# A change to a kernel

A Trainium2 kernel in raw Bass. Each change is traced through the code before it is run; then its result is given, and at the end why.

## The inputs

From the reference program:

~~~python
kernel_name = 'mk_conv_attn_hybrid_d2_conv_nchw256_r2_df0b41'
~~~

The reference program's inputs, by name, type and shape:

~~~text
x: float32 [4, 128, 32, 32]
L0_conv_wK: float32 [128, 128, 1, 1]
L0_conv_wQ: float32 [128, 128, 2, 2]
L0_conv_wV: float32 [128, 128, 2, 2]
L0_conv_q_w: float32 [128, 128]
L0_conv_q_b: float32 [128]
L0_conv_k_w: float32 [64, 128]
L0_conv_k_b: float32 [64]
L0_conv_v_w: float32 [64, 128]
L0_conv_v_b: float32 [64]
L0_conv_ln_g: float32 [128]
L0_conv_ln_b: float32 [128]
L0_conv_o_w: float32 [128, 128]
L0_conv_o_b: float32 [128]
L1_attn_W_q: float32 [128, 64]
L1_attn_W_k: float32 [128, 64]
L1_attn_W_v: float32 [128, 64]
L1_attn_W_o: float32 [64, 128]
L1_attn_b_o: float32 [128]
L1_ffn_router_w: float32 [8, 128]
L1_ffn_w1: float32 [8, 341, 128]
L1_ffn_w2: float32 [8, 128, 341]
L1_ffn_w3: float32 [8, 341, 128]
~~~

## The kernel

This version passes the check below. Parts that the changes do not touch are left out, as marked.

~~~python
from contextlib import ExitStack
import concourse.bass as bass
from concourse import mybir
F32 = mybir.dt.float32
F32R = mybir.dt.float32r
I32 = mybir.dt.int32
ALU = mybir.AluOpType
ACT = mybir.ActivationFunctionType
AX = mybir.AxisListType
P = 128
B, C, HW = 4, 128, 1024
NT = HW // P
HEADS, HD, KEYS = 4, 32, 256
U = 64
E, H = 8, 341
HC = 114
CHUNKS = 3
HALF_B = 2
TT = HALF_B * NT
HALF_TOK = TT * P
NB = 8
NC = 4
SLOT_TILES = -(-(2 * HALF_TOK // P + E - 1) // NB) * NB
TURNS = SLOT_TILES // NB
SLOTS = SLOT_TILES * P
ROW = C + 2
Y_ROWS = 2 * HALF_TOK + SLOTS
CONV_SCALE = float(HD) ** -0.5
TOK_SCALE = float(U) ** -0.5
GROUP = 4
DISPATCH_FROM = 10
MAGIC = 0x5F3759DF
BIG = -3.0e38
CUT = 512
NEWTON = 3
SLOTS_OF_STEP = 3
PRE = "xn - kT0 kT1 qv0 qv1 Q0 Q1 V K"
EARLY = "cs0 - - cs1 - ca0 - ca1 c0 c1 o0 o1 t0 t1 - ts0 - ts1 - ta0 - ta1"
MID = "l0 l1 v0 v1 q0 k0 k1 q1"
POST = "ps0 - - ps1 - pa0 - pa1+pc r0 r1 g0 g1"
ROUTE = "ra rb rc rank rd re rf"
def units(text, b):
    return [[(u, b) for u in slot.split("+") if u != "-"] for slot in text.split()]
def overlay(base, *others):
    slots = base + [[] for _ in range(max(at + len(more) for at, more in others) - len(base))]
    for at, more in others:
        for i, slot in enumerate(more):
            slots[at + i] = slots[at + i] + slot
    return slots
AT = 1
WEIGHTS = [[(u, e)] for u in ("wa", "wb", "wc") for e in range(E)]
PHASES = [
    ("conv", 0, overlay(WEIGHTS, (3, units(PRE, 1))), []),
    ("conv", 1, overlay(units(PRE, 2), (AT, units(EARLY, 0))), []),
    ("conv", 2, overlay(units(MID, 0), (AT, units(EARLY, 1))), []),
    ("tok", 0, overlay(units(PRE, 3), (AT, units(EARLY, 2))), []),
    ("conv", 3, overlay(units(MID, 1), (AT, units(POST, 0))), []),
    ("tok", 1, overlay(units(MID, 2), (AT, units(EARLY, 3))), []),
    ("tok", 2, overlay(units(MID, 3), (AT, units(POST, 1)), (14, units(ROUTE, 0))), []),
    ("tok", 3, overlay([], (AT, units(POST.replace("+pc", ""), 2))), []),
]
FIRST = units(PRE, 0)
LAST = overlay(units("ps0+ps1 - - pa0+pa1+pc - r0 r1 g0 g1 ra rb rc rank rd re rf", 3), (2, units("pc", 2)))
LAST = [[(u, b if u[0] != "r" or u in ("r0", "r1") else 1) for u, b in slot] for slot in LAST]
STEPS = NT * len(PHASES)
def flat(slots):
    return [f for slot in slots for f in slot]
LAST_UNITS = flat(LAST)
FILLERS = flat(FIRST) + [f for _, _, inner, behind in PHASES for f in flat(inner + behind)] + LAST_UNITS
BANKED = [f for f in FILLERS if f[0] in "kT0 kT1 qv0 qv1 Q0 Q1 K V c0 c1 o0 o1 t0 t1 l0 l1 q0 q1 k0 k1 v0 v1 r0 r1 g0 g1 wa wb wc rank".split()]
NORMS = [f for f in FILLERS if f[0] in ("cs1", "ts1", "ps1")]
CONV_SET = [0, 1, 0, 0]
TOK_SET = [0, 0, 1, 0]
def build(nc, a, out):
    ctx = ExitStack()
    with ctx:
        def sb(name, shape, dt=F32):
            return ctx.enter_context(nc.sbuf_tensor(name, shape, dt))
        def ps(name, shape, dt=F32):
            return ctx.enter_context(nc.psum_tensor(name, shape, dt))
        def sem(name):
            return ctx.enter_context(nc.semaphore(name))
        ident = sb("ident", [P, P])
        ones = sb("ones", [P, P])
        spare = sb("spare", [P, 2])
        before = sb("before", [P, P])
        groups = sb("groups", [P, P])
        rev = sb("rev", [P, TT, E])
        tile_no = sb("tile_no", [P, SLOT_TILES, E])
        router_in = sb("router_in", [E, C])
        rows_in = sb("rows_in", [1, 3, P])
        q_b = sb("q_b", [P, 1])
        k_b = sb("k_b", [P, 1])
        ln_g = sb("ln_g", [P, 1])
        ln_b = sb("ln_b", [P, 1])
        wK_T = sb("wK_T", [P, C])
        wQV_T = sb("wQV_T", [P, 4, 2, C])
        q_wT = sb("q_wT", [P, P])
        k_wT = sb("k_wT", [P, P])
        v_wT = sb("v_wT", [P, P])
        o_wT = sb("o_wT", [P, P])
        o_wTg = sb("o_wTg", [P, P])
        Wq2 = sb("Wq2", [P, P])
        Wk2 = sb("Wk2", [P, P])
        Wv2 = sb("Wv2", [P, P])
        Wo2 = sb("Wo2", [P, C])
        router_T = sb("router_T", [P, P])
        v_b_rows = sb("v_b_rows", [P, P])
        o_b_rows = sb("o_b_rows", [P, P])
        b_o_rows = sb("b_o_rows", [P, P])
        w13_T = sb("w13_T", [P, E, 2 * H])
        w2_T = sb("w2_T", [P, E, CHUNKS * C])
        x = sb("x", [P, B, HW])
        chan = sb("chan", [P, B, 2, 6])
        chan_mv = sb("chan_mv", [P, B, 2])
        grp = sb("grp", [P, B, 2])
        dev = sb("dev", [P, B])
        gvar = sb("gvar", [P, 8])
        operandT = sb("operandT", [P, HW])
        wK_in, qw_in, kw_in, vw_in, ow_in = (operandT[:, k * P:(k + 1) * P] for k in range(5))
        qvT = sb("qvT", [P, 2, 2, C])
        Qhi = sb("Qhi", [P, HW], F32R)
        Qlo = sb("Qlo", [P, HW], F32R)
        Khi = sb("Khi", [P, HEADS, KEYS], F32R)
        Klo = sb("Klo", [P, HEADS, KEYS], F32R)
        QS = [sb("QS", [P, HW], F32R)[:, :], Qhi[:, :]]
        KH = [sb("KH", [P, HW], F32R)[:, :], Qlo[:, :]]
        KL = [sb("KL", [P, HW], F32R)[:, :], Khi[:, :, :].rearrange("p h k -> p (h k)")]
        heads = lambda t: t.rearrange("p (h k) -> p h k", h=HEADS)
        late = sb("late", [P, 6 * HW])
        QH_, QL_ = [Qhi[:, :], QS[0]], [Qlo[:, :], KH[0]]
        KH_, KL_ = [Khi[:, :, :], heads(KL[0])], [Klo[:, :, :], heads(sb("Klo2", [P, HW], F32R)[:, :])]
        V4 = sb("V4", [P, 2, 2, P])
        Vt = sb("Vt", [P, 2, NT, U])
        shared = sb("shared", [P, 4 * HW])
        probs = shared[:, 0:2 * HW].rearrange("p (i n) -> p i n", i=2)
        probsT = shared[:, 2 * HW:4 * HW].rearrange("p (i n) -> p i n", i=2)
        outT = sb("outT", [P, 2, P])
        piece = lambda i: late[:, i * HW:(i + 1) * HW].rearrange("p (i c) -> p i c", i=NT)
        w1stage = late[:, 3 * HW:3 * HW + CHUNKS * E * C].rearrange("p (c e n) -> p c e n", c=CHUNKS, e=E)
        normed = piece(0)
        conv_out = [piece(1), piece(2)]
        tok = [piece(3), piece(4), piece(5)]
        lnb_rep = sb("lnb_rep", [P, P])
        pixels = sb("pixels", [P, HW])
        xn_b = x_new = pixels
        taps = sb("taps", [P, 4, 256])
        wQ_in, wV_in = (taps[:, 2 * k:2 * k + 2, :].rearrange("p t n -> p (t n)") for k in range(2))
        t1 = sb("t1", [P, B * NT, C])
        w3stage = t1[:, 0:CHUNKS * E, :].rearrange("p (c e) n -> p c e n", c=CHUNKS)
        rows_both = sb("rows_both", [P, 2 * TT * ROW])
        rows = [rows_both[:, k * TT * ROW:(k + 1) * TT * ROW].rearrange("p (i c) -> p i c", i=TT) for k in range(2)]
        w2stage = rows_both[:, 0:E * H].rearrange("p (e h) -> p e h", e=E)
        logits = sb("logits", [P, 2 * TT, E])
        stats = sb("stats", [P, NT, 6])
        mv = sb("mv", [P, NT, 2])
        rs_v = sb("rs_v", [P, NT])
        rs_a = sb("rs_a", [P, NT])
        rs_y = sb("rs_y", [P, NT])
        minus_half = sb("minus_half", [P, NT])
        rs_i = sb("rs_i", [P, NT], I32)
        rowmax = sb("rowmax", [P, 2, HEADS])
        negmax = sb("negmax", [P, 2, HEADS])
        rowsum = sb("rowsum", [P, 4, HEADS])
        rowinv = sb("rowinv", [P, 4, HEADS])
        r8 = {n: sb("r_" + n, [P, TT, E]) for n in ("eq", "w", "oh1", "oh2", "l2", "ex", "a", "c0", "c1", "rank", "tmp")}
        r1 = {n: sb("r1_" + n, [P, TT]) for n in ("m1", "m2", "mw", "z", "e2", "p1", "p2", "g1", "g2", "s", "pos")}
        pos_i = sb("pos_i", [P, 2, 2, TT], I32)
        cnt = sb("cnt", [P, E])
        cnt_i = sb("cnt_i", [P, E], I32)
        cum = [sb(f"cum{k}", [P, E]) for k in range(2)]
        tile_cmp = sb("tile_cmp", [P, SLOT_TILES, E])
        tile_sum = sb("tile_sum", [P, SLOT_TILES])
        tile_expert = sb("tile_expert", [P, 2, SLOT_TILES], I32)
        empty = w13_T[:, :, :].rearrange("p e h -> p (e h)")[:, 0:SLOT_TILES * ROW].rearrange("p (k c) -> p k c", c=ROW)
        def carve(base, at, n, width):
            return base[:, at:at + n * width].rearrange("p (i n) -> p i n", i=n), at + n * width
        xs = sb("xs", [P, NB, ROW])
        hid, at = carve(late, 0, NC, CHUNKS * HC)
        y12, at = carve(late, at, 2, 4 * 2 * C)
        y12 = y12.rearrange("p i (t n) -> p i t n", t=4)
        res = x[:, 0, :].rearrange("p (i n) -> p i n", i=2)
        assert at <= SLOT_TILES * ROW
        hidT, at = carve(shared, 0, NC, CHUNKS * P)
        act_h, at = carve(shared, at, NC, H)
        xsT, at = carve(shared, at, NC, P)
        ys, at = carve(shared, at, NC, C)
        assert at <= 4 * HW
        slots = [nc.dram_tensor(f"slots{h}", [SLOTS, ROW], F32).ap() for h in range(2)]
        y_rows = [nc.dram_tensor(f"y_rows{h}", [Y_ROWS, C], F32).ap() for h in range(2)]
        S = [ps(f"S{i}", [P, HW]) for i in range(2)]
        OM, PO, TA, TB = (ps(n, [P, 512]) for n in ("OM", "PO", "TA", "TB"))
        names = """x_in w_in const_z const_set pad_z wt_done wt_used bias_done bias_used
            gn_pe gn_dve w1_in w3_in w2stage_in small_in rows_in dve_pre
            scores_done neg_ready exp_done pt_done ptA_copied ptB_copied pv_done ot_copied post_done post_used
            dve_step fill_done fill_copied0 fill_copied1 xn_ready taps_ready hi_done x_added lo_ready norm_stats norm_step norm_rstd normed_ready
            tok_ready rows_set
            r_exp_in r_exp r_cnt_in route_done pool_step init_z init_done dispatched0 dispatched1
            xs_in0 xs_in1 xs_in2 xs_in3 xs_in4 xs_in5 xs_in6 xs_in7 xsT_pe xsT_act h_pe silu_done hid_ready hT_pe hT_dve y_pe ys_ready
            ys_out0 ys_out1 ys_out2 ys_out3 ys_out4 ys_out5 ys_out6 ys_out7
            y12_in0 y12_in1 sum_step sum_ready fin_pe fin_act out_done0 out_done1""".split()
        s = {n: sem(n) for n in names}
        xs_in = [s[f"xs_in{k}"] for k in range(NB)]
        ys_out = [s[f"ys_out{k}"] for k in range(NB)]
        y12_in = [s[f"y12_in{k}"] for k in range(2)]
        N_W = 21
        SMALL_T = [
            (wK_in[:, :], wK_T[:, :]),
            *[(wQ_in[:, tap:C * 4:4], wQV_T[:, tap, 0, :]) for tap in range(4)],
            *[(wV_in[:, tap:C * 4:4], wQV_T[:, tap, 1, :]) for tap in range(4)],
            (qw_in[:, :], q_wT[:, :]), (kw_in[:, :], k_wT[:, :]), (vw_in[:, :], v_wT[:, :]), (ow_in[:, :], o_wT[:, :]),
        ]
        SMALL_BANK = [OM, PO, TA, TB]
        BANKS = [TA, TB]
        out_r = out.rearrange("b c h w -> c b (h w)")
        block = ctx.enter_context(nc.Block())
        def tile(i):
            return slice(i * P, (i + 1) * P)
        def wait_if(eng, semaphore, value):
            if not (isinstance(value, int) and value <= 0):
                eng.wait_ge(semaphore, value)
        def nth(f):
            return BANKED.index(f) + 1
        def banked_before(f):
            return sum(g in BANKED for g in FILLERS[:FILLERS.index(f)])
        def before_it(f, *names):
            return sum(g[0] in names for g in FILLERS[:FILLERS.index(f)])
        def bank_of(f):
            return 1 if f in LAST_UNITS else BANKED.index(f) % 2
        def turn_of(f):
            return sum(bank_of(g) == bank_of(f) for g in BANKED[:BANKED.index(f) + 1])
        def wait_copied(eng, *fs):
            for f in fs:
                eng.wait_ge(s[f"fill_copied{bank_of(f)}"], turn_of(f))
        def norm_of(f):
            return NORMS.index(({"c": "cs1", "l": "ts1", "r": "ps1"}.get(f[0][0]) if f[0][1] in "01" else f[0][0] + "s1", f[1]))
        def normed_of(f):
            if f[0][0] in "ctlo" and f[1] == 2:
                return pixels[:, :].rearrange("p (i c) -> p i c", i=NT)
            return {len(NORMS) - 2: taps[:, :, :].rearrange("p t n -> p (t n)").rearrange("p (i c) -> p i c", i=NT),
                    len(NORMS) - 1: pixels[:, :].rearrange("p (i c) -> p i c", i=NT)}.get(norm_of(f), normed)
# ... lines 242 to 247 left out
                    def slot(i):
                        n = SLOTS_OF_STEP * j + i
                        for f in inner[n] if n < len(inner) else []:
                            fill(*f)
                        if n == SLOTS_OF_STEP * NT - 1:
                            for f in flat(behind):
                                fill(*f)
                    step(NT * p + j, slot)
            tail()
        def phase_of(g):
            return PHASES[g // NT][0], PHASES[g // NT][1], g % NT
        OFFSET = {"B": 0, "T": 1, "D": -2, "C": -1}
        def schedule(eng, half, stages, fill):
            def step(q, k, i=None):
                for name, stage in stages:
                    d = OFFSET[name]
                    if i is not None and not 0 <= i + d < SLOT_TILES:
                        continue
                    qq = q + (k + d) // NB
                    stage(qq * NB + (k + d) % NB, qq, (k + d) % NB)
# ... lines 268 to 299 left out
                def load(i, q, k):
                    wait_if(sp, ys_out[k], q * 16)
                    row = bass.ds(i * P, P) if not isinstance(i, int) else slice(i * P, i * P + P)
                    sp.dma_start(xs[:, k, :], slots[half][row, :]).then_inc(xs_in[k], 16)
# ... lines 304 to 327 left out
        def _(pool):
# ... lines 329 to 358 left out
            def dispatch(half, j):
                pool.indirect_dma_start(
                    slots[half], bass.IndirectOffsetOnAxis(pos_i[:, half, j % 2, j // 2:j // 2 + 1], 0),
                    rows[j % 2][:, j // 2, :], None).then_inc(s[f"dispatched{j // (2 * NT)}"], 16)
            def scatter(half, k):
                pool.indirect_dma_start(
                    y_rows[half], bass.IndirectOffsetOnAxis(xs[:, k, C:C + 1].bitcast(I32), 0),
                    ys[:, k % NC, :], None).then_inc(ys_out[k], 16)
# ... lines 367 to 385 left out
            for f in FILLERS:
                fill(*f)
                if f == ("rf", 0):
                    pool.wait_ge(s["init_done"], 32)
                    pool.wait_ge(s["rows_set"], 2 * HALF_B)
# ... lines 391 to 414 left out
        def _(act):
# ... lines 416 to 456 left out
            def probs_copy(g):
                act.wait_ge(s["pt_done"], g + 1)
                wait_if(act, s["pv_done"], g - 1)
                act.activation(probsT[:, g % 2, CUT:HW], S[g % 2][:, CUT:HW], ACT.Copy).then_inc(s["ptB_copied"], 1)
            def out_copy(g):
                act.wait_ge(s["pv_done"], g + 1)
                wait_if(act, s["post_done"], g - 1)
                act.activation(outT[:, g % 2, :], OM[:, 0:P], ACT.Copy).then_inc(s["ot_copied"], 1)
# ... lines 465 to 477 left out
            def tail():
                out_copy(STEPS - 1)
            def fill(u, b):
                f = (u, b)
                if f == ("wa", 0):
                    act.wait_ge(s["init_done"], 32)
                if f in BANKED and u not in ("V", "wc", "o0", "o1", "g0", "g1", "rank"):
                    act.wait_ge(s["fill_done"], nth(f))
                bank = BANKS[bank_of(f)] if f in BANKED else None
# ... lines 487 to 489 left out
                T = TOK_SET[b] if b < B else 0
# ... lines 491 to 525 left out
                elif u == "pc":
# ... lines 527 to 530 left out
                    for k in range(2):
                        act.activation(rows[k][:, i:i + NT, 0:C], normed_of(f), ACT.Copy).then_inc(s["rows_set"], 1)
                elif u == "rb":
                    act.wait_ge(s["r_exp_in"], b + 1)
                    act.activation(r8["ex"][:, :, :], r8["ex"][:, :, :], ACT.Exp).then_inc(s["r_exp"], 1)
            act.wait_ge(s["w_in"], 16 * N_W)
            run_phases(step, fill, tail)
            def x_copy(n, q, k):
                act.wait_ge(s["xsT_pe"], n + 1)
                wait_if(act, s["h_pe"], n - (NC - 1))
                act.activation(xsT[:, k % NC, :], OM[:, 0:P], ACT.Copy).then_inc(s["xsT_act"], 1)
            def silu(n, q, k):
                act.wait_ge(s["h_pe"], n + 1)
                wait_if(act, s["hid_ready"], n - (NC - 1))
                act.activation(act_h[:, k % NC, :], S[k % 2][:, 0:H], ACT.Silu).then_inc(s["silu_done"], 1)
            def gate(n, q, k):
                act.wait_ge(s["y_pe"], n + 1)
                wait_if(act, ys_out[(k - NC) % NB], (q + (k - NC) // NB + 1) * 16)
                act.activation(ys[:, k % NC, :], PO[:, 0:P], ACT.Copy, scale=xs[:, k, C + 1:C + 2]).then_inc(s["ys_ready"], 1)
# ... lines 550 to 557 left out
        def _(dve):
            class Steps:
                def __init__(self, semaphore, base):
                    self.semaphore, self.base, self.n = semaphore, base, 0
                def __call__(self, ins):
                    ins.then_inc(self.semaphore, 1)
                    self.n += 1
                    dve.wait_ge(self.semaphore, self.base + self.n)
            def rsqrt(link, y, v, n, eps):
                h, t = rs_v[:, 0:n], rs_a[:, 0:n]
                link(nc.vector.tensor_scalar(h, v, eps, None, ALU.add))
                link(nc.vector.tensor_scalar(rs_i[:, 0:n], h.bitcast(I32), 1, None, ALU.logical_shift_right))
                link(nc.vector.tensor_scalar(y.bitcast(I32), rs_i[:, 0:n], -1.0, float(MAGIC), ALU.mult, ALU.add))
                for _ in range(NEWTON):
                    link(nc.vector.tensor_tensor(t, y, y, ALU.mult))
                    link(nc.vector.scalar_tensor_tensor(out=t, in0=t, scalar=-0.5, in1=h, op0=ALU.mult, op1=ALU.mult))
                    link(nc.vector.scalar_tensor_tensor(out=y, in0=t, scalar=1.5, in1=y, op0=ALU.add, op1=ALU.mult))
# ... lines 575 to 612 left out
            def row_max(g):
                kind, b, j = phase_of(g)
                dve.wait_ge(s["scores_done"], g + 1)
                wait_if(dve, s["exp_done"], g - 1)
                n = HEADS if kind == "conv" else 1
                link(nc.vector.tensor_reduce(rowmax[:, g % 2, 0:n], S[g % 2][:, :].rearrange("p (h k) -> p h k", h=n),
                                             AX.X, ALU.max))
                nc.vector.tensor_scalar(negmax[:, g % 2, 0:n], rowmax[:, g % 2, 0:n],
                                        -(CONV_SCALE if kind == "conv" else TOK_SCALE), None, ALU.mult).then_inc(s["neg_ready"], 1)
            def probs_copy(g):
                dve.wait_ge(s["pt_done"], g + 1)
                wait_if(dve, s["pv_done"], g - 1)
                nc.vector.tensor_copy(probsT[:, g % 2, 0:CUT], S[g % 2][:, 0:CUT]).then_inc(s["ptA_copied"], 1)
            def normalise(g):
                kind, b, j = phase_of(g)
# ... lines 628 to 653 left out
            def tail():
                normalise(STEPS - 2)
                normalise(STEPS - 1)
            def statistics(f, src, half):
                tiles = range(4 * half, 4 * half + 4)
                for i in tiles:
                    last = nc.vector.bn_stats(stats[:, i, :], src[:, i, :])
                link(last)
                for i in tiles:
                    last = nc.vector.bn_aggr(mv[:, i, :], stats[:, i, :])
                if half == 1:
                    last.then_inc(s["norm_stats"], 1)
            def apply_norm(f, src, half):
                n = norm_of(f)
                dve.wait_ge(s["norm_rstd"], n + 1)
                wait_if(dve, s["fill_done"], banked_before(f))
                wait_if(dve, s["tok_ready"], 2 * before_it(f, "ta1"))
                wait_if(dve, s["rows_set"], 2 * before_it(f, "pc") - (2 if f in LAST_UNITS else 0))
                for i in range(4 * half, 4 * half + 4):
                    last = nc.vector.tensor_scalar(normed_of(f)[:, i, :], src[:, i, :], mv[:, i, 0:1], rs_y[:, i:i + 1],
                                                   ALU.subtract, ALU.mult)
                last.then_inc(s["normed_ready"], 1)
            def fill(u, b):
                f = (u, b)
                V = nc.vector
                if u in ("Q0", "Q1", "K", "q0", "q1", "k0", "k1"):
                    dve.wait_ge(s["hi_done"], sum(g[0] in ("Q0", "Q1", "K", "q0", "q1", "k0", "k1") for g in FILLERS[:FILLERS.index(f) + 1]))
                elif u in ("V", "wc", "o0", "o1", "g0", "g1", "re"):
                    dve.wait_ge(s["fill_done"], nth(f if u != "re" else ("rank", b)))
                bank = BANKS[bank_of(f)] if f in BANKED else None
                half = int(u[-1]) if u[-1] in "01" else 0
                r = slice(half * 512, (half + 1) * 512)
                copied = lambda ins: ins.then_inc(s[f"fill_copied{bank_of(f)}"], 1)
                T = TOK_SET[b] if b < B else 0
                V = nc.vector
# ... lines 689 to 732 left out
                elif u in ("g0", "g1"):
                    i = b * NT + 4 * half
                    copied(V.tensor_copy(logits[:, i:i + 4, :], bank[:, :].rearrange("p (i e) -> p i e", i=4)[:, :, 0:E]))
                elif u in ("ra", "rb", "rc", "rd", "re", "rf"):
                    route(u, b)
            def route(part, half):
                step = link
                V = nc.vector
                f = ("rank", half)
                bank = BANKS[bank_of(f)]
                copied = lambda ins: ins.then_inc(s[f"fill_copied{bank_of(f)}"], 1)
                L = logits[:, half * TT:(half + 1) * TT, :]
                wide = lambda t: t[:, :].unsqueeze(2).broadcast_to((P, TT, E))
                R, r = r8, r1
                def first_of(values, m, onehot):
                    step(V.tensor_reduce(r[m][:, :], values, AX.X, ALU.max))
                    step(V.tensor_tensor(R["eq"][:, :, :], values, wide(r[m]), ALU.is_equal))
                    step(V.tensor_tensor(R["w"][:, :, :], R["eq"][:, :, :], rev[:, :, :], ALU.mult))
                    step(V.tensor_reduce(r["mw"][:, :], R["w"][:, :, :], AX.X, ALU.max))
                    step(V.tensor_tensor(R[onehot][:, :, :], R["w"][:, :, :], wide(r["mw"]), ALU.is_equal))
                if part == "ra":
                    wait_copied(dve, *((g, HALF_B * half + k) for g in ("g0", "g1") for k in range(HALF_B)))
                    first_of(L, "m1", "oh1")
                    V.tensor_tensor(R["ex"][:, :, :], L, wide(r["m1"]), ALU.subtract).then_inc(s["r_exp_in"], 1)
                    step(V.scalar_tensor_tensor(out=R["l2"][:, :, :], in0=R["oh1"][:, :, :], scalar=BIG, in1=L,
                                                op0=ALU.mult, op1=ALU.add))
                if part == "rb":
                    first_of(R["l2"][:, :, :], "m2", "oh2")
                    step(V.tensor_tensor(R["a"][:, :, :], R["oh1"][:, :, :], R["oh2"][:, :, :], ALU.add))
                if part == "rc":
                    src = "a"
                    for n, d in enumerate((1, 2, 4, 8)):
# ... lines 765 to 768 left out
                    V.tensor_tensor(R["c0"][:, :, :], R["c1"][:, :, :], R["a"][:, :, :], ALU.subtract).then_inc(s["r_cnt_in"], 1)
                if part == "rd":
                    dve.wait_ge(s["r_exp"], half + 1)
                    step(V.tensor_reduce(r["z"][:, :], R["ex"][:, :, :], AX.X, ALU.add))
# ... lines 773 to 783 left out
                    for k, p in enumerate(("p1", "p2")):
                        step(V.tensor_tensor(rows[k][:, :, C + 1], r[p][:, :], r["z"][:, :], ALU.mult))
                if part == "re":
                    step(V.tensor_scalar(cnt_i[:, :], bank[:, 128:128 + E], float(P - 1), None, ALU.add))
                    step(V.tensor_scalar(cnt_i[:, :], cnt_i[:, :], 7, None, ALU.logical_shift_right))
# ... lines 789 to 799 left out
                    step(V.tensor_scalar(cum[1][:, :], cum[1][:, :], float(P), None, ALU.mult))
                    copied(V.tensor_tensor(R["rank"][:, :, :], bank[:, 0:TT * E].rearrange("p (i e) -> p i e", e=E),
                                           cum[1][:, :].unsqueeze(1).broadcast_to((P, TT, E)), ALU.add))
                    wait_copied(dve, f)
                if part == "rf":
                    for k, oh in enumerate(("oh1", "oh2")):
                        step(V.tensor_tensor(R["tmp"][:, :, :], R["rank"][:, :, :], R[oh][:, :, :], ALU.mult))
                        step(V.tensor_reduce(r["pos"][:, :], R["tmp"][:, :, :], AX.X, ALU.add))
                        last = V.tensor_copy(pos_i[:, half, k, :], r["pos"][:, :])
# ... lines 809 to 815 left out
            def hidden(n, q, k):
                dve.wait_ge(s["silu_done"], n + 1)
                wait_if(dve, s["hT_pe"], n - (NC - 1))
                nc.vector.tensor_tensor(hid[:, k % NC, 0:H], S[k % 2][:, 512:512 + H], act_h[:, k % NC, :], ALU.mult).then_inc(s["hid_ready"], 1)
            def hidden_copy(n, q, k):
                dve.wait_ge(s["hT_pe"], n + 1)
                wait_if(dve, s["y_pe"], n - (NC - 1))
                nc.vector.tensor_copy(hidT[0:HC, k % NC, :], TA[0:HC, 0:CHUNKS * P]).then_inc(s["hT_dve"], 1)
# ... lines 824 to 834 left out
        def _(pe):
# ... lines 836 to 858 left out
            def scores(g):
# ... lines 860 to 864 left out
                for half in range(2):
# ... lines 866 to 874 left out
                    else:
                        T = TOK_SET[b]
# ... lines 877 to 879 left out
            def probs_T(g):
                pe.wait_ge(s["exp_done"], g + 1)
                for k in range(8):
                    last = tr(S[g % 2][:, tile(k)], probs[:, g % 2, tile(k)], ident[:, :])
                last.then_inc(s["pt_done"], 1)
# ... lines 885 to 901 left out
            def post_of(g):
                kind, b, j = phase_of(g)
                pe.wait_ge(s["ot_copied"], g + 1)
                wait_if(pe, s["post_used"], g)
                out_ = PO[:, 0:P]
                if kind == "conv":
                    last = tr(out_, outT[:, g % 2, :], ident[:, :])
                else:
                    last = mm(out_, outT[:, g % 2, :], Wo2[:, :], start=True, stop=True)
                last.then_inc(s["post_done"], 1)
# ... lines 912 to 926 left out
            def tail():
                post_of(STEPS - 2)
                values(STEPS - 1)
                post_of(STEPS - 1)
            def fill(u, b):
# ... lines 932 to 941 left out
                elif u in ("c0", "l0", "r0", "c1", "l1", "r1"):
                    pe.wait_ge(s["normed_ready"], 2 * norm_of(f) + 1 + half)
                elif u == "rank":
                    pe.wait_ge(s["r_cnt_in"], b + 1)
                elif u in ("wa", "wb"):
# ... lines 947 to 994 left out
                elif u in ("g0", "g1"):
                    for i in range(4):
                        last = mm(bank[:, tile(i)], operandT[:, tile(4 * half + i)], router_T[:, :], start=True, stop=True)
                elif u == "rank":
                    mm(bank[:, 0:TT * E], before[:, :], r8["a"][:, :, :].rearrange("p i e -> p (i e)"), start=True, stop=False)
                    mm(bank[:, 0:TT * E], ones[:, :], r8["c0"][:, :, :].rearrange("p i e -> p (i e)"), start=False, stop=True)
# ... lines 1001 to 1003 left out
            def token_T(n, q, k):
                pe.wait_ge(xs_in[k], q * 16 + 16)
                wait_if(pe, s["xsT_act"], n)
                tr(OM[:, 0:P], xs[:, k, 0:C], ident[:, :]).then_inc(s["xsT_pe"], 1)
            def hidden(n, q, k):
                e = expert_of(n)
                pe.wait_ge(s["xsT_act"], n + 1)
                wait_if(pe, s["hid_ready"], n - 1)
                for m in range(2):
                    last = mm(S[k % 2][:, m * 512:m * 512 + H], xsT[:, k % NC, :],
                              w13_T[:, bass.ds(e, 1), m * H:(m + 1) * H].rearrange("p a h -> p (a h)"), start=True, stop=True)
                last.then_inc(s["h_pe"], 1)
            def hidden_T(n, q, k):
                pe.wait_ge(s["hid_ready"], n + 1)
                wait_if(pe, s["hT_dve"], n)
                for c in range(CHUNKS):
                    last = tr(TA[0:HC, tile(c)], hid[:, k % NC, c * HC:(c + 1) * HC], ident[:, :])
                last.then_inc(s["hT_pe"], 1)
            def output(n, q, k):
                e = expert_of(n)
                pe.wait_ge(s["hT_dve"], n + 1)
                wait_if(pe, s["ys_ready"], n)
                for c in range(CHUNKS):
                    last = mm(PO[:, 0:P], hidT[0:HC, k % NC, tile(c)],
                              w2_T[0:HC, bass.ds(e, 1), tile(c)].rearrange("p a c -> p (a c)"), start=(c == 0), stop=(c == CHUNKS - 1))
                last.then_inc(s["y_pe"], 1)
            def expert_of(n):
                te = tile_expert[0:1, :, :].rearrange("p h i -> p (h i)")
                i = bass.ds(n, 1) if not isinstance(n, int) else slice(n, n + 1)
                return pe.value_load(te[:, i], min_val=0, max_val=E - 1)
# ... lines 1034 to 1037 left out
            for q in range(2 * TT // 4):
# ... lines 1039 to 1041 left out
                T = TA if q % 2 == 0 else TB
# ... lines 1043 to 1045 left out
INPUTS = ["x"] + ["L0_conv_" + n for n in "wK wQ wV q_w q_b k_w k_b v_w v_b ln_g ln_b o_w o_b".split()] + \
    ["L1_attn_" + n for n in "W_q W_k W_v W_o b_o".split()] + ["L1_ffn_" + n for n in "router_w w1 w2 w3".split()]
def kernel(**inputs):
# ... lines 1049 to 1053 left out
    for name in INPUTS:
        v = np.ascontiguousarray(inputs[name])
        arrays["in_" + name] = v
        aps[name] = nc.dram_tensor("in_" + name, v.shape, mybir.dt.from_np(v.dtype), kind="ExternalInput").ap()
    out = nc.dram_tensor("out", (B, C, 32, 32), F32, kind="ExternalOutput").ap()
# ... lines 1059 to 1062 left out
~~~

## The check

Each version is built for the chip and then run in the instruction-level simulator with its race detector on. The run must end, and the outputs must be finite and agree with the reference within bounds. A version can fail by a data race, a semaphore race, a deadlock, NaN or inf, wrong values, a read of memory that it has not written, or a refusal by the build. The simulator fills memory that was never written with NaN and refuses most reads of bytes that still belong to an earlier tile.

## Change 1, to the kernel above

~~~diff
--- before.py
+++ after.py
@@ -31,7 +31,7 @@
 DISPATCH_FROM = 10
 MAGIC = 0x5F3759DF
 BIG = -3.0e38
-CUT = 512
+CUT = 640
 NEWTON = 3
 SLOTS_OF_STEP = 3
 PRE = "xn - kT0 kT1 qv0 qv1 Q0 Q1 V K"
~~~

### Trace

1. The diff has one hunk: `CUT = 512` becomes `CUT = 640`. In the printed lines it is used by `probs_copy` on ScalarE (`S[g % 2][:, CUT:HW]` into `probsT[:, g % 2, CUT:HW]`) and `probs_copy` on VectorE (`S[g % 2][:, 0:CUT]` into `probsT[:, g % 2, 0:CUT]`). It touches PSUM tensors S0 and S1, SBUF `probsT`, and semaphores `pt_done`, `ptA_copied`, `ptB_copied`, `pv_done`.

2. Coverage. With HW = 1024, VectorE copies columns 0..639 and ScalarE 640..1023. Together they cover all 1024 columns once, with no gap and no overlap. Each 128-column tile k lies wholly in one share: k = 0..4 VectorE, k = 5..7 ScalarE. No byte of `probsT` is left unwritten and none is written twice.

3. Who writes S before these reads? `probs_T` does eight transposes into `S[g % 2][:, tile(k)]`, and only the last carries `then_inc(s["pt_done"], 1)`. Both copies wait for `pt_done >= g + 1`. The Trainium skill (TensorE) states that matmuls complete in program order, so tile 4, now read by VectorE, is complete at that wait. This closes.

4. Overwriting `probsT`. At g = 0 and 1 the wait value g - 1 is at most 0, so `wait_if` skips it and the buffers are fresh. At g = 2 both engines wait for `pv_done >= 1`, at g = 63 for 62. The consumer two steps back used the same `g % 2` buffer. Both engines carry the same wait, so moving columns from one to the other changes nothing here.

5. Does `values` read tile 4 after the right semaphore? Its lines are left out, as are the waits in `scores` that precede overwriting S. Whether either names CUT or a fixed 4 cannot be read; no fault is rested on them. The increments stay one per step each, so counts still match.

6. PSUM banks. S0 and S1 are [128, 1024] fp32, 4096 bytes per partition, so two 2 KiB banks each: columns 0..511 in the first, 512..1023 in the second. With CUT at 512, VectorE stayed in the first bank and ScalarE in the second. With 640, VectorE reads the first bank and columns 512..639 of the second; ScalarE reads 640..1023, also in the second. Both operands span all 128 partitions, hence every quadrant.

7. Is there an order between these two reads? For g = 0: VectorE waits for `pt_done >= 1` and reads; ScalarE waits for `pt_done >= 1` and reads. The increments `ptA_copied` and `ptB_copied` come at the ends, and neither printed `probs_copy` waits for the other's. The other wait, on `pv_done`, is an earlier step's event and is common to both. At g = 31 both wait for 32 on `pt_done` and 30 on `pv_done`; at g = 63 for 64 and 62. Each time the same transpose releases both, with nothing ordering one copy against the other.

8. Do disjoint columns, or the fact that both are reads, excuse it? The Trainium skill's PSUM page says they do not: any two different engines on one bank and quadrant at once raise a collision, ScalarE read with VectorE read included, also at disjoint columns, and the readers mostly get wrong data. Whether the check's detector reports read against read is not printed; the check's list does name a PSUM bank conflict among the data races.

9. Does the passing layout share a bank like this elsewhere? In the expert part `silu` reads `S[k % 2][:, 0:H]` on ScalarE and `hidden` reads `S[k % 2][:, 512:512 + H]` on VectorE: columns 0..340 and 512..852, separate banks. That placement matches the old cut at the bank edge.

10. Legality. The VectorE copy has 640 fp32 elements from PSUM to SBUF crossing a bank edge; `row_max` already reads all 1024 columns of S in one VectorE instruction. The ScalarE copy shrinks to 384 elements. Starts at 640 × 4 = 2560 bytes are aligned. No allocation changes. No deadlock arises, since no wait moved.

11. Weighing: values, coverage, counts and operands all hold. The one fault found is that VectorE and ScalarE access the second bank of S0 or S1 without order, released together at each of the 64 steps. The forecast is a PSUM bank conflict, reported as a data race; the remaining doubt is whether two reads are flagged.

Verdict before the run: it fails with a data race (chance of passing: 35 in 100).

### Result

The version failed with a data race.

~~~text
PsumBankConflict: PSUM bank conflict (core 0): Activation READ(S0) and the earlier DVE READ(S0) both use PSUM bank 1, partitions 0-31, and nothing orders them: the earlier instruction is DVE instruction #64 and engine Activation is only synchronized with DVE instructions through #61.
Prior Instruction I-2528 : DVE TensorCopy wait:S[pt_done]>=1 out=[dt.float32@shared_set+2048:[[4096, 128], [1, 640]]] in=[dt.float32@S0_set:[[1024, 128], [1, 640]]]  update:S[ptA_copied]++1
Current Instruction I-930 : ACT Activation wait:S[pt_done]>=1 out=[dt.float32@shared_set+2688:[[4096, 128], [1, 384]]] in=[dt.float32@S0_set+640:[[1024, 128], [1, 384]], 0, 1, 0] func=ActivationFunctionType.Copy  update:S[ptB_copied]++1
~~~

## Trying a fix

Steps 6 to 8 found this fault. The message names its first occurrence, g = 0: DVE instruction #64 reads S0 columns 0..639, Activation reads 640..1023, both in bank 1, and Activation knows DVE only through #61. A repair that keeps `CUT = 640` must order the two copies at every g. The ScalarE copy can wait for `ptA_copied`, which already counts one per step.

~~~diff
--- before.py
+++ after.py
@@ -458,4 +458,5 @@
                 act.wait_ge(s["pt_done"], g + 1)
                 wait_if(act, s["pv_done"], g - 1)
+                act.wait_ge(s["ptA_copied"], g + 1)
                 act.activation(probsT[:, g % 2, CUT:HW], S[g % 2][:, CUT:HW], ACT.Copy).then_inc(s["ptB_copied"], 1)
             def out_copy(g):
~~~

The VectorE copy of step g raises `ptA_copied` to g + 1 on completion, so the ScalarE read of bank 1 now follows it, while the 640-column share stays. Counts do not change. The new risk is a cycle: a VectorE filler before its copy might wait for a ScalarE filler that stands after the ScalarE copy, and those step orders are left out. The message shows the VectorE read first at g = 0, which speaks for this direction. Chance of passing: 80 in 100.

The patched version passed the check.

The run confirms that ordering the two copies ends the conflict, and that the feared wait cycle does not arise; it was not run on a chip. The patch cures the fault and keeps `CUT = 640`. It gives up the overlap of the two copies: ScalarE now waits also for columns 0..511, which lie in the other bank.

## Why change 1 failed

The rule that decides the case is the PSUM page's of the Trainium skill: two engines may not be in one bank and quadrant at once, reads included, and disjoint columns do not excuse it. Before the change `CUT = 512` fell on the bank edge, so each engine had its own bank and the copies needed no order.

A chip would be harmed whenever the reads overlap in bank 1: that page measures ScalarE-read with VectorE-read in one bank and quadrant as raising `PSUM_COLLISION`, mostly with wrong data.

The trace in hindsight. One statement is false: step 8 says that the check's list names a PSUM bank conflict among the data races, but the printed list names a data race and no PSUM bank conflict; it is the message's `PsumBankConflict` that shows the conflict is counted as one. The rest of steps 6 to 8 decided it. Recounted: 8 phases of 8 steps give 64 steps, the last being g = 63; 640 × 4 = 2560 bytes; 1024 - 640 = 384 elements. The doubt in steps 8 and 11, whether two reads are flagged, is settled: they are. Step 5 set the left-out lines of `values` and `scores` aside and rested nothing on them; the pass of the patched version does not show what those lines contain.

To carry over. When a constant divides a PSUM tensor between two engines, compute the bank of each share's first and last column: if both shares enter one 2 KiB bank on the same quadrant, look for a chain of waits that orders them, even when both only read.
